# A change to a kernel

A Trainium2 kernel in raw Bass. Each change is traced through the code before it is run; then its result is given, and at the end why.

## The inputs

The reference program's inputs, by name, type and shape:

~~~text
x: float32 [16, 64, 256]
ctx_512: float32 [16, 64, 64]
L0_ffn_w_router: float32 [2, 256]
L0_ffn_w_fc: float32 [2, 1024, 256]
L0_ffn_w_proj: float32 [2, 256, 1024]
L1_xattn_Wq: float32 [256, 256]
L1_xattn_Wkv_expand: float32 [512, 64]
L1_xattn_Wout: float32 [256, 256]
L1_ffn_down_w: float32 [256, 128]
L1_ffn_down_b: float32 [128]
L1_ffn_up_w: float32 [128, 256]
L1_ffn_up_b: float32 [256]
L1_ffn_router_w: float32 [256, 8]
L1_ffn_router_b: float32 [8]
L1_ffn_shared_w1: float32 [128, 128]
L1_ffn_shared_b1: float32 [128]
L1_ffn_shared_w2: float32 [128, 128]
L1_ffn_shared_b2: float32 [128]
L1_ffn_core_w: float32 [256, 256]
L1_ffn_core_b: float32 [256]
L1_ffn_e0_w1: float32 [128, 128]
L1_ffn_e0_b1: float32 [128]
L1_ffn_e0_w2: float32 [128, 128]
L1_ffn_e0_b2: float32 [128]
L1_ffn_e1_w1: float32 [128, 256]
L1_ffn_e1_b1: float32 [256]
L1_ffn_e1_w2: float32 [256, 128]
L1_ffn_e1_b2: float32 [128]
L1_ffn_e2_w1: float32 [128, 384]
L1_ffn_e2_b1: float32 [384]
L1_ffn_e2_w2: float32 [384, 128]
L1_ffn_e2_b2: float32 [128]
L1_ffn_e3_w1: float32 [128, 512]
L1_ffn_e3_b1: float32 [512]
L1_ffn_e3_w2: float32 [512, 128]
L1_ffn_e3_b2: float32 [128]
L1_ffn_e4_w1: float32 [128, 128]
L1_ffn_e4_b1: float32 [128]
L1_ffn_e4_w2: float32 [128, 128]
L1_ffn_e4_b2: float32 [128]
L1_ffn_e5_w1: float32 [128, 256]
L1_ffn_e5_b1: float32 [256]
L1_ffn_e5_w2: float32 [256, 128]
L1_ffn_e5_b2: float32 [128]
L1_ffn_e6_w1: float32 [128, 384]
L1_ffn_e6_b1: float32 [384]
L1_ffn_e6_w2: float32 [384, 128]
L1_ffn_e6_b2: float32 [128]
L1_ffn_e7_w1: float32 [128, 512]
L1_ffn_e7_b1: float32 [512]
L1_ffn_e7_w2: float32 [512, 128]
L1_ffn_e7_b2: float32 [128]
~~~

## The kernel

This version passes the check below. Parts that the changes do not touch are left out, as marked.

~~~python
import concourse.bass as bass
from concourse import mybir
from contextlib import ExitStack
fp32 = mybir.dt.float32
bf16 = mybir.dt.bfloat16
u32 = mybir.dt.uint32
ALU = mybir.AluOpType
ACT = mybir.ActivationFunctionType
AX = mybir.AxisListType
P = 128
B, S, D = 16, 64, 256
TILES = B * S // P
# ... lines 13 to 17 left out
NH1, HD1 = 16, 16
# ... lines 19 to 27 left out
MASKED = -3.0e38
PARTS = 3
SLOTS = 6
# ... lines 31 to 73 left out
BANKS = {"S": 4, "H": 2, "Y": 2}
FILLS = {(part, s): "S" for part, names in (("attn0", "q k s p o n"), ("attn1", "kv k q s p o x w m n a r"),
# ... lines 76 to 91 left out
        for part, costs in COST.items()}
# ... lines 93 to 99 left out
    chains, after = [], {}
# ... lines 101 to 127 left out
        for part, n, first, second in (("ffn0", BLOCKS0, "u", "d"), ("ffn1", NCH1, "c", "w")):
# ... lines 129 to 144 left out
    chains, before = chains_and_orders()
# ... lines 146 to 188 left out
            if any(f not in finish for f in before.get(s, [])):
                continue
            if head and s[0][0] == "f" and s[2] == "v":
                continue
            if gelus and (s[0], s[2]) in EXPS and gelus[0] < GROUPS - 2:
                continue
            choices.append((s, c) + tried(s))
        now = max(free["pe"], min(x[2] for x in choices)) + SLACK
        s, c, _, ready, free = max((x for x in choices if x[2] <= now), key=lambda x: urgency(x[0]))
        plan.append(s)
        finish[s] = ready
        taken[c[0]] += 1
        if FILLS.get((s[0], s[2])):
            rings[FILLS[s[0], s[2]]].append(ready)
        if s[0][0] == "f" and s[2] in "vx":
            head = s if s[2] == "v" else None
    return plan
def mixed_network(nc: bass.Bass, x, ctx_in, ctxT, wr0, wf0, wp0, wq1, wkv1, wo1, down_w, down_b,
                  up_w, bias_rows, router_w, router_rows, core_w, w1, b1, w2, b2, out):
    ctx = ExitStack()
    with ctx:
        def sb(name, shape, dt):
            return ctx.enter_context(nc.sbuf_tensor(name, shape, dt))
        def ps(name, shape, dt):
            return ctx.enter_context(nc.psum_tensor(name, shape, dt))
        def sem(name):
            return ctx.enter_context(nc.semaphore(name))
        X = sb("X", [P, TILES, D], fp32)
        C = sb("C", [P, TILES, CTX], fp32)
        CT = sb("CT", [CTX, B * S], fp32)
        CD = sb("CD", [P, B, CTX], fp32)
        WR0 = sb("WR0", [P, DC, E0], fp32)
        WF0 = sb("WF0", [P, E0, DC, HID0], fp32)
        WP0 = sb("WP0", [P, E0, K0, D], fp32)
        WQ1 = sb("WQ1", [P, DC, D], fp32)
        WKV1 = sb("WKV1", [CTX, 2 * D], fp32)
        WO1 = sb("WO1", [P, DC, D], fp32)
        DW = sb("DW", [P, DC, L], fp32)
        DB = sb("DB", [P, 1], fp32)
        UW = sb("UW", [P, D], fp32)
        BR = sb("BR", [P, 2, D], fp32)
        RW = sb("RW", [P, DC, E1], fp32)
        RR = sb("RR", [P, 2, E1], fp32)
        CW = sb("CW", [P, DC, D], fp32)
        W1 = sb("W1", [P, NCH1, P], fp32)
        B1 = sb("B1", [P, NCH1], fp32)
        W2 = sb("W2", [P, NCH1, L], fp32)
        B2 = sb("B2", [P, E1 + 1], fp32)
        identf = sb("identf", [P, P], fp32)
# ... lines 238 to 244 stand in the diff
        rbias = sb("rbias", [P, E1], fp32)
        GB1 = sb("GB1", [P, NCH1], fp32)
        Y0s = sb("Y0s", [P, E1], fp32)
        Y0n = sb("Y0n", [P, E1], fp32)
        Cb = sb("Cb", [P, 1], fp32)
        stats = sb("stats", [P, 4, 6], fp32)
        mv = sb("mv", [P, 4, 2], fp32)
        vare = sb("vare", [P, 4], fp32)
        rstd = sb("rstd", [P, 4], fp32)
        MN = sb("MN", [P, 4, NH0], fp32)
        rec = sb("rec", [P, 4, NH0], fp32)
        Q = sb("Q", [P, 2, D], fp32)
        QR = sb("QR", [P, 2, D], fp32)
        QS = sb("QS", [P, 2, NH0, 64], bf16)
        KR = sb("KR", [P, 2, CTX], fp32)
        KS = sb("KS", [P, 2, NKV0, 64], bf16)
        QT = sb("QT", [P, 2, NH0 // 2, P], bf16)
        K2 = sb("K2", [P, 2, NKV0, 2, 2, S], bf16)
        PT = sb("PT", [P, 2, NH0 // 2, P], fp32)
        V2 = sb("V2", [P, 2, 2, NKV0, 2, 16], fp32)
        OT = QT[:, :, 0:8, :].bitcast(fp32).rearrange("p t (a b) s -> p t a (b s)", b=2)
        O0 = QR
        XA = sb("XA", [P, 2, D], fp32)
        XAT = sb("XAT", [P, 2, DC, P], fp32)
        R1 = sb("R1", [P, 2, D], fp32)
# ... lines 270 to 280 stand in the diff
        statsf = sb("statsf", [P, 2, 6], fp32)
        mvf = sb("mvf", [P, 2, 2], fp32)
        varef = sb("varef", [P, 2], fp32)
        rstdf = sb("rstdf", [P, 2], fp32)
        XN = sb("XN", [P, 2, D], fp32)
        XT0 = sb("XT0", [P, DC, GT], fp32)
        XT1 = sb("XT1", [P, DC, GT], fp32)
        lg = {part: sb(f"lg_{part}", [P, 2, E1], fp32) for part in ("ffn0", "ffn1")}
        pr = {part: sb(f"pr_{part}", [P, 2, E1], fp32) for part in ("ffn0", "ffn1")}
        lmax = {part: sb(f"lmax_{part}", [P, 2], fp32) for part in ("ffn0", "ffn1")}
        lsum = {part: sb(f"lsum_{part}", [P, 2], fp32) for part in ("ffn0", "ffn1")}
        G0 = sb("G0", [P, 2, E0], fp32)
        HH = sb("HH", [P, 2, 512], fp32)
        R0 = sb("R0", [P, 2, 512], fp32)
        A0 = sb("A0", [P, 2, 2, GT], fp32)
        top = sb("top", [P, 2, 8], fp32)
        topi = sb("topi", [P, 2, 8], u32)
        topf = sb("topf", [P, 2, 8], fp32)
        dlt = sb("dlt", [P, 2], fp32)
        ge = sb("ge", [P, 2], fp32)
        gk = sb("gk", [P, 2, 2], fp32)
        oh = sb("oh", [P, 2, E1], fp32)
        gate = sb("gate", [P, 2, E1], fp32)
        GR = sb("GR", [P, 2, E1], fp32)
        GS = sb("GS", [P, 2, 4, E1], bf16)
        GTT = sb("GTT", [32, GT], bf16)
        GX = sb("GX", [P, DC, GT], fp32)
        GH = sb("GH", [P, GT], fp32)
        A1, YS, YG = A0[:, :, 0, :], HH[:, :, 0:GT], R0[:, :, 0:GT]
        ACC = sb("ACC", [P, GT], fp32)
        bank = {n: [ps(f"{n}{i}", [P, 512], fp32) for i in range(k)] for n, k in BANKS.items()}
        plan = make_plan()
        BY_ACT = {("attn0", s) for s in "qpo"} | {("attn1", s) for s in "xqmpoa"}
        BY_ACT |= {("ffn0", "x"), ("ffn1", "x"), ("ffn1", "g"), ("ffn1", "d"), ("ffn1", "c")}
        READERS = ("act", "dve")
        full = {b: sem(f"{b}_full") for b in BANKS}
        free = {(b, r): sem(f"{b}_free_{r}") for b in BANKS for r in READERS}
        uses, order, reads = {}, {b: [] for b in BANKS}, dict.fromkeys(free, 0)
        for step in plan:
            b = FILLS.get((step[0], step[2]))
            if b:
                shared_expert = step[0] == "ffn1" and step[2] == "y" and step[3] == 0
                r = "act" if (step[0], step[2]) in BY_ACT or shared_expert else "dve"
                reads[b, r] += 1
                uses[step] = b, len(order[b]), free[b, r], reads[b, r]
                order[b].append(step)
        def at(*step):
            b, u, _, _ = uses[step]
            return bank[b][u % BANKS[b]]
        def read_out(eng, *step):
            _, _, done, n = uses[step]
            eng.wait_ge(done, n)
        def claim(eng, *step):
            b, u, _, _ = uses[step]
            if u >= BANKS[b]:
                read_out(eng, *order[b][u - BANKS[b]])
            return at(*step), full[b]
        def filled(eng, *step):
            b, u, done, _ = uses[step]
            eng.wait_ge(full[b], u + 1)
            return at(*step), done
        EXP0 = [x for x in plan if x[0] == "attn0" and x[2] == "e"]
        LN = [x for x in plan if x[2] == "v"]
        TURNS = [x for x in plan if x[0][0] == "f" and x[2] == "x"]
        LOGITS = [x for x in plan if x[0][0] == "f" and x[2] == "r"]
        ROUTES = [x for x in plan if (x[0], x[2]) in (("ffn0", "g"), ("ffn1", "e"))]
        ROUTED = {(x[0], x[1]): i + 1 for i, x in enumerate(ROUTES)}
        def block_used(eng, n):
            g, i = divmod(n, BLOCKS0)
            if i == BLOCKS0 - 1:
                filled(eng, "ffn0", g, "y", 1)
            else:
                eng.wait_ge(a0_used, g * (BLOCKS0 - 1) + i + 1)
        INNER = [k for k, (e, c) in enumerate(WORK) if c < CH1[e] - 1]
        def chunk_used(eng, n):
            g, i = divmod(n, NCH1)
            e, c = WORK[i]
            if i in INNER:
                eng.wait_ge(a1_used, g * len(INNER) + INNER.index(i) + 1)
            else:
                filled(eng, "ffn1", g, "y", EXPERTS.index(e))
        ld_x = [sem(f"ld_x{t}") for t in range(TILES)]
        ld_c = sem("ld_c")
        ld_cd = sem("ld_cd")
        ld_f0 = sem("ld_f0")
        ld_p0 = sem("ld_p0")
        ld_kv = sem("ld_kv")
        ld_qo = sem("ld_qo")
        ld_w1 = sem("ld_w1")
# ... lines 370 to 375 stand in the diff
        rstd_ready = sem("rstd_ready")
        qs_ready = sem("qs_ready")
        ks_ready = sem("ks_ready")
        exp_ready = sem("exp_ready")
        xa_ready = sem("xa_ready")
        kh_ready = sem("kh_ready")
        qs1_ready = sem("qs1_ready")
        ks1_ready = sem("ks1_ready")
        ms1_ready = sem("ms1_ready")
        xn_ready = sem("xn_ready")
        z_ready = sem("z_ready")
        e_ready = sem("e_ready")
        half_ready = sem("half_ready")
        a0_ready = sem("a0_ready")
        a0_used = sem("a0_used")
        a1_used = sem("a1_used")
        dlt_ready = sem("dlt_ready")
        ge_ready = sem("ge_ready")
        gs_ready = sem("gs_ready")
        gx_ready = sem("gx_ready")
        gb1_ready = sem("gb1_ready")
        ys_ready = sem("ys_ready")
        acc_ready = sem("acc_ready")
        stored = sem("stored")
        biased = sem("biased")
        dve_step = sem("dve_step")
        pool_step = sem("pool_step")
        def slot(part, t):
            return 2 * (part == "attn1") + t % 2
        def chain(eng, step):
            done = [0]
            def link(ins):
                done[0] += 1
                ins.then_inc(step, 1)
                eng.wait_ge(step, done[0])
            return link
        def run(handlers):
            for part, n, stage, i in plan:
                f = handlers.get((part, stage))
                if f:
                    f(n, i)
        def flat(ap):
            letters = "abcdefg"[:len(ap.shape) - 1]
            return ap.rearrange(f"p {' '.join(letters)} -> p ({' '.join(letters)})") if len(letters) > 1 else ap
        block = ctx.enter_context(nc.Block())
        SMALL = 9
        @block.sync
        def _(sp):
            def rows(t):
                sp.dma_start(X[:, t, :], x[t * P:(t + 1) * P, :]).then_inc(ld_x[t], 16)
            rows(0)
            sp.dma_start(C[:, :, :], ctx_in.rearrange("(t p) d -> p t d", p=P)).then_inc(ld_c, 16)
            rows(1)
            sp.dma_start(CT[:, :], ctxT).then_inc(ld_kv, 16)
            sp.dma_start(WKV1[:, :], wkv1).then_inc(ld_kv, 16)
            for half in range(2):
                sp.dma_start(CD[half * S:(half + 1) * S, :, :], ctx_in.rearrange("(b s) d -> s b d", s=S)
                             ).then_inc(ld_cd, 16)
            sp.dma_start(W2[:, :, :], w2).then_inc(ld_w2, 16)
            rows(2)
            rows(3)
            sp.dma_start(WR0[:, :, :], wr0).then_inc(ld_f0, 16)
            for e in range(E0):
                sp.dma_start(WF0[:, e, :, :], wf0[:, e, :, :]).then_inc(ld_f0, 16)
                sp.dma_start(WP0[:, e, :, :], wp0[:, e, :, :]).then_inc(ld_p0, 16)
            for t in range(4, TILES):
                rows(t)
            sp.dma_start(WQ1[:, :, :], wq1).then_inc(ld_qo, 16)
            sp.dma_start(WO1[:, :, :], wo1).then_inc(ld_qo, 16)
            sp.dma_start(W1[:, :, :], w1).then_inc(ld_w1, 16)
            for t in range(TILES):
                read_out(sp, "ffn1", t // 2, "o", t % 2)
                sp.dma_start(out[t * P:(t + 1) * P, :], X[:, t, :]).then_inc(stored, 16)
            sp.wait_ge(stored, 16 * TILES)
        @block.scalar
        def _(act):
            for dst, src in ((DW[:, :, :], down_w), (DB[:, :], down_b), (UW[:, :], up_w), (BR[:, :, :], bias_rows),
                             (RW[:, :, :], router_w), (RR[:, :, :], router_rows), (CW[:, :, :], core_w),
                             (B1[:, :], b1), (B2[:, :], b2)):
                act.dma_start(dst, src).then_inc(ld_small, 16)
            def evacuate(part, stage, dst, src):
                def f(n, i):
                    b, done = filled(act, part, n, stage, i)
                    nc.scalar.copy(dst(n, i), src(b, i)).then_inc(done, 1)
                return {(part, stage): f}
            def heads(b, rows, k):
                return b[:, :].bitcast(bf16)[0:rows, 0:k * P].rearrange("p (n c) -> p n c", c=P)
            h = {}
            h |= evacuate("attn0", "q", lambda t, i: QT[:, t % 2, 8 * i:8 * i + 8, :], lambda b, i: heads(b, P, 8))
            h |= evacuate("attn0", "p", lambda t, i: flat(PT[:, t % 2, 4 * i:4 * i + 4, :]), lambda b, i: b[:, :])
# ... lines 466 to 472 stand in the diff
            h |= evacuate("ffn0", "x", lambda g, i: flat(XT0[:, :, :]), lambda b, i: b[:, :])
            h |= evacuate("ffn1", "x", lambda g, i: flat(XT1[:, :, :]), lambda b, i: b[:, :])
            h |= evacuate("ffn1", "g", lambda g, i: GTT[:, :], lambda b, i: b[:, :].bitcast(bf16)[0:32, 0:GT])
            def values0(t):
                if t == 0:
                    act.wait_ge(ld_cd, 32)
                    act.wait_ge(v2_filled, 2)
                if t >= 2:
                    filled(act, "attn0", t - 2, "o", 0)
                for half in range(2):
                    rows = slice(half * S, (half + 1) * S)
                    nc.scalar.copy(V2[rows, t % 2, :, :, half, 0:HD0], CD[rows, 2 * t:2 * t + 2, :].rearrange(
                        "p b (k d) -> p b k d", d=HD0)).then_inc(v2_ready, 1)
            def exps0(t, c):
                read_out(act, "attn0", t, "s", c)
                e = flat(PT[:, t % 2, 4 * c:4 * c + 4, :])
                nc.scalar.activation(e, e, ACT.Exp, scale=HD0 ** -0.5).then_inc(exp_ready, 1)
                if c == 3:
                    values0(t)
            def probs1(t, c):
                b, done = filled(act, "attn1", t, "p", c)
                nc.scalar.activation(flat(PT1[:, t % 2, 8 * c:8 * c + 8, :]), b[:, :], ACT.Exp,
                                     scale=HD1 ** -0.5).then_inc(done, 1)
            def keys1(t, _):
                b, _ = filled(act, "attn1", t, "kv", 0)
                if t >= 2:
                    filled(act, "attn1", t - 2, "o", 1)
                key = b[:, 0:D].rearrange("p (h d) -> p h d", d=HD1)
                nc.scalar.copy(KQS[:, t % 2, :, 0, :], key).then_inc(kh_ready, 1)
                nc.scalar.copy(KQS[:, t % 2, :, 3, :], key).then_inc(kh_ready, 1)
                nc.scalar.copy(KQS[:, t % 2, :, 5, :], key).then_inc(kh_ready, 1)
                nc.scalar.copy(V1[:, t % 2, :, 0:HD1], b[:, D:2 * D].rearrange("p (h d) -> p h d", d=HD1)
                               ).then_inc(kh_ready, 1)
            def exps(which, e):
                def f(g, _):
                    act.wait_ge(z_ready, LOGITS.index((which, g, "r", 0)) + 1)
                    nc.scalar.activation(pr[which][:, :, 0:e], lg[which][:, :, 0:e], ACT.Exp).then_inc(e_ready, 1)
                return f
            def half(g, i):
                n = g * BLOCKS0 + i
                b, _ = filled(act, "ffn0", g, "u", i)
                if n >= 2:
                    read_out(act, "ffn0", (n - 2) // BLOCKS0, "u", (n - 2) % BLOCKS0)
                nc.scalar.activation(HH[:, n % 2, :], b[:, :], ACT.Copy, scale=0.5).then_inc(half_ready, 1)
            def top_exp(g, _):
                act.wait_ge(dlt_ready, g + 1)
                nc.scalar.activation(ge[:, :], dlt[:, :], ACT.Exp).then_inc(ge_ready, 1)
            def gelu_biases(g, _):
                act.wait_ge(ld_small, 16 * SMALL)
                nc.scalar.activation(GB1[:, :], B1[:, :], ACT.Gelu).then_inc(gb1_ready, 1)
            def inner(g, _):
# ... lines 524 to 526 left out
                nc.scalar.activation(flat(GX[:, :, :]), flat(XT1[:, :, :]), ACT.Gelu).then_inc(gx_ready, 1)
# ... lines 528 to 555 left out
        def _(pool):
            link = chain(pool, pool_step)
            nc.gpsimd.memset(mhalf[:, :], -0.5)
            nc.gpsimd.memset(flat(KS[:, :, :, :]), 0.0)
            def identity(m):
                link(nc.gpsimd.memset(m[:, :], 0.0))
                return nc.gpsimd.affine_select(out=m[:, :], in_=m[:, :], compare_op=ALU.not_equal, fill=1.0, base=0,
                                               pattern=[[-1, P]], channel_multiplier=1)
            link(identity(identb))
# ... lines 565 to 569 left out
                    pool.wait_ge(var_ready, i + 1)
                    nc.gpsimd.tensor_tensor(dst, src, mhalf[:, 0:dst.shape[1]], ALU.pow).then_inc(rstd_ready, 1)
                return f
            def keys0(t, _):
                if t == 0:
                    pool.wait_ge(ld_c, 16)
                if t >= 2:
                    filled(pool, "attn0", t - 2, "k", 0)
                key = C[:, t, :].rearrange("p (k d) -> p k d", d=HD0)
                rest = KR[:, t % 2, :].rearrange("p (k d) -> p k d", d=HD0)
                def column(s):
                    return KS[:, t % 2, :, s * HD0:(s + 1) * HD0]
                link(nc.gpsimd.tensor_copy(column(0), key))
                link(nc.gpsimd.tensor_tensor(rest, key, column(0), ALU.subtract))
                nc.gpsimd.tensor_copy(column(3), key)
                nc.gpsimd.tensor_copy(column(5), key)
                link(nc.gpsimd.tensor_copy(column(1), rest))
                nc.gpsimd.tensor_copy(column(4), rest)
                nc.gpsimd.tensor_tensor(column(2), rest, column(1), ALU.subtract).then_inc(ks_ready, 1)
            def keys1(t, _):
                read_out(pool, "attn1", t, "kv", 0)
                rest = R1[:, t % 2, :].rearrange("p (h d) -> p h d", d=HD1)
                link(nc.gpsimd.tensor_scalar(KQS[:, t % 2, :, 1, :], rest, 1.0, 0.0, ALU.mult, ALU.add))
                nc.gpsimd.tensor_scalar(KQS[:, t % 2, :, 4, :], rest, 1.0, 0.0, ALU.mult, ALU.add)
                nc.gpsimd.tensor_tensor(KQS[:, t % 2, :, 2, :], rest, KQS[:, t % 2, :, 1, :], ALU.subtract
                                        ).then_inc(ks1_ready, 1)
            def biases(g, _):
                if g == 0:
                    pool.wait_ge(ld_small, 16 * SMALL)
                    link(nc.gpsimd.tensor_tensor(BR[:, 0, :], BR[:, 0, :], BR[:, 1, :], ALU.add))
                pool.wait_ge(xn_ready, 2 * TURNS.index(("ffn1", g, "x", 0)) + 2)
                for t in (2 * g, 2 * g + 1):
                    nc.gpsimd.tensor_tensor(X[:, t, :], X[:, t, :], BR[:, 0, :], ALU.add).then_inc(biased, 1)
            def square(g, i):
                n = g * BLOCKS0 + i
                read_out(pool, "ffn0", g, "u", i)
                if n >= 2:
                    block_used(pool, n - 2)
                nc.gpsimd.tensor_tensor(flat(A0[:, n % 2, :, :]), R0[:, n % 2, :], R0[:, n % 2, :], ALU.mult
                                        ).then_inc(a0_ready, 1)
            def first(t, i):
                norm("attn0")(t, i)
                keys0(t, i)
                if t != 1:
                    return
                link(nc.gpsimd.memset(flat(V2[:, :, :, :, :, :]), 0.0))
                for half in range(2):
                    ones = nc.gpsimd.memset(V2[half * S:(half + 1) * S, :, :, :, half, HD0:HD0 + 1].rearrange(
                        "p t b k c -> p (t b k) c"), 1.0)
# ... lines 619 to 632 stand in the diff
                for b in range(2):
                    rows = slice(b * S, (b + 1) * S)
                    link(nc.gpsimd.affine_select(out=maskS[rows, :], in_=maskS[rows, :], compare_op=ALU.is_ge,
                                                 fill=MASKED, base=0, pattern=[[-1, S]], channel_multiplier=1))
                    link(nc.gpsimd.affine_select(out=maskT[rows, :], in_=maskT[rows, :], compare_op=ALU.is_ge,
# ... lines 638 to 643 stand in the diff
        def _(dve):
            link = chain(dve, dve_step)
            def setup():
                nc.vector.memset(V1[:, :, :, HD1 + 1:32], 0.0)
                nc.vector.memset(V1[:, :, :, HD1:HD1 + 1], 1.0)
                link(nc.vector.memset(GS[:, :, 3, :].bitcast(u32), 0))
            def variance(part):
                def f(n, _):
                    one = part[0] == "a"
                    tiles = [n] if one else [2 * n, 2 * n + 1]
                    if part == "attn0":
                        dve.wait_ge(ld_x[n], 16)
                    j = slot(part, n)
                    st = [stats[:, j, :]] if one else [statsf[:, k, :] for k in range(2)]
                    m = [mv[:, j, :]] if one else [mvf[:, k, :] for k in range(2)]
                    for k, t in enumerate(tiles):
                        link(nc.vector.bn_stats(st[k], X[:, t, :]))
                    for k, t in enumerate(tiles):
                        link(nc.vector.bn_aggr(m[k], st[k]))
                    src, dst = (mv[:, j:j + 1, 1], vare[:, j:j + 1]) if one else (mvf[:, :, 1], varef[:, :])
                    nc.vector.tensor_scalar(dst, src, EPS, None, ALU.add).then_inc(var_ready, 1)
                return f
            def normed(part, n, k, t, dst):
                j = slot(part, n)
                m, r = (mv[:, j, 0:1], rstd[:, j:j + 1]) if part[0] == "a" else (mvf[:, k, 0:1], rstdf[:, k:k + 1])
                return nc.vector.tensor_scalar(dst, X[:, t, :], m, r, ALU.subtract, ALU.mult)
            def wait_rstd(part, n):
                dve.wait_ge(rstd_ready, LN.index((part, n, "v", 0)) + 1)
            def queries0(t, _):
                wait_rstd("attn0", t)
                link(normed("attn0", t, 0, t, Q[:, t % 2, :]))
                if t >= 2:
                    filled(dve, "attn0", t - 2, "q", 1)
                q = Q[:, t % 2, :].rearrange("p (h d) -> p h d", d=HD0)
                rest = QR[:, t % 2, :].rearrange("p (h d) -> p h d", d=HD0)
                s = QS[:, t % 2, :, 0:SLOTS * HD0].rearrange("p h (s d) -> p h s d", d=HD0)
                link(nc.vector.tensor_copy(s[:, :, 0:3, :], q.unsqueeze(2).to_broadcast([P, NH0, 3, HD0])))
                link(nc.vector.tensor_tensor(rest, q, s[:, :, 0, :], ALU.subtract))
                link(nc.vector.tensor_copy(s[:, :, 3:5, :], rest.unsqueeze(2).to_broadcast([P, NH0, 2, HD0])))
                nc.vector.tensor_tensor(s[:, :, 5, :], rest, s[:, :, 3, :], ALU.subtract).then_inc(qs_ready, 1)
            def blocks0(t, _):
                b, done = filled(dve, "attn0", t, "k", 0)
                for half in range(2):
                    rows = slice(half * S, (half + 1) * S)
                    ins = nc.vector.tensor_copy(K2[rows, t % 2, :, :, half, :], b[:, :].bitcast(bf16)[rows, :].rearrange(
                        "p (k b t) -> p k b t", k=NKV0, b=2))
                    if half == 0:
                        link(ins)
                ins.then_inc(done, 1)
            def scores_less_max0(t, c):
# ... lines 694 to 696 left out
                scores = b[:, :].rearrange("p (h t) -> p h t", t=S)
                least = MN[:, slot("attn0", t), 8 * c:8 * c + 8]
                link(nc.vector.tensor_reduce(least, scores, AX.X, ALU.max, negate=True))
                nc.vector.tensor_tensor(flat(PT[:, t % 2, 4 * c:4 * c + 4, :]).rearrange("p (h t) -> p h t", t=S), scores,
                                        least.unsqueeze(2).to_broadcast([P, 8, S]), ALU.add).then_inc(done, 1)
            def largest1(t, c):
                b, done = filled(dve, "attn1", t, "s", c)
                nc.vector.tensor_reduce(MN[:, slot("attn1", t), 8 * c:8 * c + 8],
                                        b[:, :].rearrange("p (h t) -> p h t", t=S), AX.X, ALU.max, negate=True
                                        ).then_inc(done, 1)
            def shifts1(t, _):
                read_out(dve, "attn1", t, "s", 1)
                m, s = MN[:, slot("attn1", t), 0:NH1], MS1[:, t % 2, :, :]
                link(nc.vector.tensor_copy(s[:, 0, :], m))
                nc.vector.tensor_tensor(s[:, 1, :], m, s[:, 0, :], ALU.subtract).then_inc(ms1_ready, 1)
            def result0(t, _):
# ... lines 713 to 715 left out
                link(nc.vector.tensor_tensor(O0[:, t % 2, :].rearrange("p (h d) -> p h d", d=HD0), N[:, :, 0:HD0],
                                             rec[:, slot("attn0", t), :].unsqueeze(2).to_broadcast([P, NH0, HD0]), ALU.mult))
# ... lines 718 to 725 left out
            def keys1(t, _):
# ... lines 727 to 730 left out
                nc.vector.tensor_tensor(R1[:, t % 2, :].rearrange("p (h d) -> p h d", d=HD1),
                                        b[:, 0:D].rearrange("p (h d) -> p h d", d=HD1), KQS[:, t % 2, :, 0, :],
# ... lines 733 to 738 left out
            def queries1(t, _):
                b, done = filled(dve, "attn1", t, "w", 0)
                filled(dve, "attn1", t, "k", 1)
                q = b[:, 0:D].rearrange("p (h d) -> p h d", d=HD1)
                rest = R1[:, t % 2, :].rearrange("p (h d) -> p h d", d=HD1)
                s = KQS[:, t % 2, :, :, :]
                link(nc.vector.tensor_copy(s[:, :, 0:3, :], q.unsqueeze(2).to_broadcast([P, NH1, 3, HD1])))
                nc.vector.tensor_tensor(rest, q, s[:, :, 0, :], ALU.subtract).then_inc(done, 1)
                read_out(dve, "attn1", t, "w", 0)
                link(nc.vector.tensor_copy(s[:, :, 3:5, :], rest.unsqueeze(2).to_broadcast([P, NH1, 2, HD1])))
                nc.vector.tensor_tensor(s[:, :, 5, :], rest, s[:, :, 3, :], ALU.subtract).then_inc(qs1_ready, 1)
            def turned_keys1(t, i):
                b, done = filled(dve, "attn1", t, "k", i)
                nc.vector.tensor_copy(KT1[:, t % 2, 8 * i:8 * i + 8, :],
                                      b[:, :].bitcast(bf16)[0:96, :].rearrange("p (n c) -> p n c", c=P)).then_inc(done, 1)
            def divide1(t, _):
                b, done = filled(dve, "attn1", t, "n", 0)
                N = b[:, :].rearrange("p (h x) -> p h x", x=32)
                link(nc.vector.reciprocal(rec[:, slot("attn1", t), 0:NH1], N[:, :, HD1]))
                nc.vector.tensor_tensor(O1[:, t % 2, :].rearrange("p (h d) -> p h d", d=HD1), N[:, :, 0:HD1],
                                        rec[:, slot("attn1", t), 0:NH1].unsqueeze(2).to_broadcast([P, NH1, HD1]), ALU.mult
# ... lines 760 to 764 left out
            def rows(part):
# ... lines 766 to 773 left out
            def less_max(which, e):
                link(nc.vector.tensor_reduce(lmax[which][:, :], lg[which][:, :, 0:e], AX.X, ALU.max))
                nc.vector.tensor_tensor(lg[which][:, :, 0:e], lg[which][:, :, 0:e], lmax[which][:, :].unsqueeze(2).to_broadcast([P, 2, e]),
                                        ALU.subtract).then_inc(z_ready, 1)
            def softmax(which, g, e):
# ... lines 779 to 781 left out
                link(nc.vector.tensor_tensor(pr[which][:, :, 0:e], pr[which][:, :, 0:e], lsum[which][:, :].unsqueeze(2).to_broadcast([P, 2, e]),
# ... lines 783 to 807 left out
            def logits1(g, _):
# ... lines 809 to 812 left out
                nc.vector.tensor_tensor(lg["ffn1"][:, :, :], b[:, 0:2 * E1].rearrange("p (t e) -> p t e", e=E1),
                                        rbias[:, :].unsqueeze(1).to_broadcast([P, 2, E1]), ALU.add).then_inc(done, 1)
                read_out(dve, "ffn1", g, "r", 0)
                less_max("ffn1", E1)
            def two_largest(g, _):
                softmax("ffn1", g, E1)
                if g == 0:
                    dve.wait_ge(pool_const, 1)
# ... lines 821 to 873 left out
            def first(t, i):
                if t == 0:
                    nc.vector.memset(QS[:, :, :, SLOTS * HD0:64], 0.0)
                    for half in range(2):
                        link(nc.vector.memset(K2[half * S:(half + 1) * S, :, :, :, 1 - half, :], 0.0))
# ... lines 879 to 883 left out
            run({("attn0", "v"): first, ("attn0", "ln"): first_queries, ("attn0", "k"): blocks0,
# ... lines 885 to 888 left out
                 ("ffn0", "v"): variance("ffn0"), ("ffn0", "ln"): rows("ffn0"), ("ffn0", "r"): logits0,
                 ("ffn0", "g"): gates0, ("ffn0", "u"): leaky, ("ffn0", "y"): result_ffn0,
                 ("ffn1", "v"): variance("ffn1"), ("ffn1", "ln"): rows("ffn1"), ("ffn1", "r"): logits1,
# ... lines 892 to 894 left out
        def _(pe):
            def mm(o, a, b, start=True, stop=True, shared=False):
                return nc.tensor.matmul(o, a, b, start=start, stop=stop, skip_group_check=shared)
            def turn_queries0(t, i):
# ... lines 899 to 901 left out
                for p in range(8):
                    pair_ = 8 * i + p
                    ins = nc.tensor.transpose(b[:, :].bitcast(bf16)[:, p * P:(p + 1) * P],
                                              flat(QS[:, t % 2, 2 * pair_:2 * pair_ + 2, :]), identb[:, :])
                ins.then_inc(done, 1)
            def turn_keys0(t, _):
                b, done = claim(pe, "attn0", t, "k", 0)
                pe.wait_ge(ks_ready, t + 1)
                for kv in range(NKV0):
                    for half in range(2):
                        ins = nc.tensor.transpose(b[:, :].bitcast(bf16)[half * S:(half + 1) * S, kv * P:(kv + 1) * P],
                                                  KS[:, t % 2, kv, :], identb[:, :])
                ins.then_inc(done, 1)
            def scores0(t, c):
# ... lines 916 to 919 left out
                for i in range(4):
                    pair_ = 4 * c + i
                    for bt in range(2):
                        ins = mm(b[bt * S:(bt + 1) * S, i * P:(i + 1) * P], QT[:, t % 2, pair_, bt * S:(bt + 1) * S],
                                 flat(K2[:, t % 2, pair_ // 2, bt, :, :]))
                ins.then_inc(done, 1)
            def turn_probs0(t, c):
                b, done = claim(pe, "attn0", t, "p", c)
                pe.wait_ge(exp_ready, EXP0.index(("attn0", t, "e", c)) + 1)
                if t == 0 and c == 0:
                    pe.wait_ge(pool_const, 1)
# ... lines 931 to 933 left out
            def values0(t, _):
# ... lines 935 to 938 left out
                for kh in range(2):
                    for bt in range(2):
                        for k4 in range(4):
                            kv = 4 * kh + k4
                            ins = mm(o[32 * k4:32 * k4 + 32, kh, :, bt, :], flat(V2[:, t % 2, bt, kv, :, :]),
                                     PT[:, t % 2, 2 * kv:2 * kv + 2, bt * S:(bt + 1) * S])
                ins.then_inc(done, 1)
            def turn_back(part, src):
                def f(t, _):
                    b, done = claim(pe, part, t, "n", 0)
                    read_out(pe, part, t, "o", 0 if part == "attn0" else 1)
                    for i in range(4):
                        o = src[:, t % 2, i]
                        o = o if len(o.shape) == 2 else flat(o)
                        ins = nc.tensor.transpose(b[:, i * P:(i + 1) * P], o, identf[:, :])
                    ins.then_inc(done, 1)
                return f
            def turn_two(stage, src, wait):
                def f(t, _):
                    b, done = claim(pe, "attn1", t, stage, 0)
                    wait(t)
                    for dc in range(DC):
                        ins = nc.tensor.transpose(b[:, dc * P:(dc + 1) * P], src[:, t % 2, dc * P:(dc + 1) * P], identf[:, :])
                    ins.then_inc(done, 1)
                return f
            def project(stage, src, w, before):
                def f(t, _):
                    b, done = claim(pe, "attn1", t, stage, 0)
                    read_out(pe, "attn1", t, before, 0)
                    if t == 0:
                        pe.wait_ge(ld_qo, 16 * 2)
                    for dc in range(DC):
                        ins = mm(b[:, 0:D], src[:, t % 2, dc, :], w[:, dc, :], start=(dc == 0), stop=(dc == DC - 1))
                    ins.then_inc(done, 1)
                return f
            def keys_values1(t, _):
                b, done = claim(pe, "attn1", t, "kv", 0)
                if t == 0:
                    pe.wait_ge(ld_kv, 16 * 2)
                mm(b[:, :], CT[:, t * P:(t + 1) * P], WKV1[:, :]).then_inc(done, 1)
            def turn_heads1(stage, src, ready):
                def f(t, i):
                    b, done = claim(pe, "attn1", t, stage, i)
                    if i == 0:
                        pe.wait_ge(ready, t + 1)
                    for h in range(8):
                        ins = nc.tensor.transpose(b[:, :].bitcast(bf16)[0:96, h * P:(h + 1) * P],
                                                  flat(src[:, t % 2, 8 * i + h, :, :]), identb[:, :])
                    ins.then_inc(done, 1)
                return f
            def scores1(t, c):
                b, done = claim(pe, "attn1", t, "s", c)
                read_out(pe, "attn1", t, "k", c)
                read_out(pe, "attn1", t, "q", c)
                mm(b[:, :], identb[:, :], maskS[:, :].unsqueeze(1).to_broadcast([P, 8, S]), stop=False, shared=True)
                for h in range(8):
                    for bt in range(2):
                        rows = slice(bt * S, (bt + 1) * S)
                        ins = mm(b[rows, h * S:(h + 1) * S], QT1[:, t % 2, 8 * c + h, rows], KT1[:, t % 2, 8 * c + h, rows],
                                 start=False, shared=True)
                ins.then_inc(done, 1)
# ... lines 1000 to 1018 stand in the diff
                if bt == 0:
                    read_out(pe, "attn1", t, "p", 1)
                rows = slice(bt * S, (bt + 1) * S)
                for hq in range(4):
                    for h4 in range(4):
                        h = 4 * hq + h4
                        ins = mm(b[32 * h4:32 * h4 + 32, hq * S:(hq + 1) * S], V1[rows, t % 2, h, :], PT1[rows, t % 2, h, :])
                ins.then_inc(done, 1)
            def turn_rows(part):
                def f(g, _):
                    b, done = claim(pe, part, g, "x", 0)
                    i = TURNS.index((part, g, "x", 0))
                    for k in range(2):
                        pe.wait_ge(xn_ready, 2 * i + k + 1)
                        for dc in range(DC):
                            ins = nc.tensor.transpose(b[:, dc * GT + k * P:dc * GT + (k + 1) * P],
                                                      XN[:, k, dc * P:(dc + 1) * P], identf[:, :])
                    ins.then_inc(done, 1)
                return f
            def route(part, xt, w, e):
                def f(g, _):
                    b, done = claim(pe, part, g, "r", 0)
                    read_out(pe, part, g, "x", 0)
                    if g == 0:
                        pe.wait_ge(*((ld_f0, 16 * 3) if part == "ffn0" else (ld_small, 16 * SMALL)))
                    for k in range(2):
                        for dc in range(DC):
                            ins = mm(b[:, k * e:(k + 1) * e], xt[:, dc, k * P:(k + 1) * P], w[:, dc, :],
                                     start=(dc == 0), stop=(dc == DC - 1))
                    ins.then_inc(done, 1)
                return f
            def up0(g, i):
                b, done = claim(pe, "ffn0", g, "u", i)
                e, c0 = divmod(2 * i, K0)
                for c in range(2):
                    for dc in range(DC):
                        ins = mm(b[:, c * GT:(c + 1) * GT], WF0[:, e, dc, (c0 + c) * P:(c0 + c + 1) * P], XT0[:, dc, :],
                                 start=(dc == 0), stop=(dc == DC - 1))
                ins.then_inc(done, 1)
            def down0(g, i):
                n = g * BLOCKS0 + i
                e, c0 = divmod(2 * i, K0)
                if i == 0:
                    for k in range(2):
                        claim(pe, "ffn0", g, "y", k)
                    if g == 0:
                        pe.wait_ge(ld_p0, 16 * 2)
                pe.wait_ge(a0_ready, n + 1)
                for k in range(2):
                    for c in range(2):
                        ins = mm(at("ffn0", g, "y", k)[:, e * D:(e + 1) * D], A0[:, n % 2, c, k * P:(k + 1) * P],
# ... lines 1070 to 1074 left out
            def turn_gates(g, _):
                b, done = claim(pe, "ffn1", g, "g", 0)
                pe.wait_ge(gs_ready, g + 1)
                for k in range(2):
                    ins = nc.tensor.transpose(b[:, :].bitcast(bf16)[0:32, k * P:(k + 1) * P], flat(GS[:, k, :, :]),
                                              identb[:, :])
                ins.then_inc(done, 1)
            def narrow(g, _):
                b, done = claim(pe, "ffn1", g, "d", 0)
                for dc in range(DC):
                    ins = mm(b[:, 0:GT], DW[:, dc, :], XT1[:, dc, :], start=(dc == 0), stop=(dc == DC - 1))
                ins.then_inc(done, 1)
            def zero_row(g, i):
# ... lines 1088 to 1091 left out
                for e in (2 * i, 2 * i + 1):
                    for c in range(CH1[e]):
                        ch = FIRST1[e] + c
                        ins = mm(b[:, e % 2:e % 2 + 1], W2[:, ch, :], GB1[:, ch:ch + 1], start=(c == 0), stop=(c == CH1[e] - 1))
                ins.then_inc(done, 1)
            def up1(g, i):
# ... lines 1098 to 1103 left out
                mm(b[:, 0:GT], W1[:, FIRST1[e] + c, :], GH[:, :]).then_inc(done, 1)
            def down1(g, i):
# ... lines 1106 to 1108 left out
                if c == 0:
# ... lines 1110 to 1112 left out
                    if e < E1:
                        mm(b[:, GT:2 * GT], selG[:, e, :], GTT[:, :])
                last_c = c == CH1[e] - 1
                ins = mm(at(*y)[:, 0:GT], W2[:, FIRST1[e] + c, :], A1[:, (g * NCH1 + i) % 2, :], start=(c == 0), stop=last_c)
                ins.then_inc(full["Y"] if last_c else a1_used, 1)
            def widen(g, k):
# ... lines 1119 to 1121 left out
                for dc in range(DC):
                    mm(b[:, 0:D], GX[:, dc, k * P:(k + 1) * P], CW[:, dc, :], start=(dc == 0), stop=False)
                if k == 0:
                    pe.wait_ge(acc_ready, g + 1)
                mm(b[:, 0:D], ACC[:, k * P:(k + 1) * P], UW[:, :], start=False).then_inc(done, 1)
# ... lines 1127 to 1142 left out
def kernel(**inputs):
# ... lines 1144 to 1152 left out
    arrays = {
        "x": a["x"].reshape(B * S, D),
        "ctx_in": a["ctx_512"].reshape(B * S, CTX),
        "ctxT": a["ctx_512"].reshape(B * S, CTX).T,
# ... lines 1157 to 1180 left out
    args.append(nc.dram_tensor("out_dram", (B * S, D), fp32, kind="ExternalOutput").ap())
    mixed_network(nc, *args)
    r = run(nc, [feed], core_ids=[0])
    return r.results[0]["out_dram"].reshape(B, S, D)
~~~

## The check

Each version is built for the chip and then run in the instruction-level simulator with its race detector on. The run must end, and the outputs must be finite and agree with the reference within bounds. A version can fail by a data race, a semaphore race, a deadlock, NaN or inf, wrong values, a read of memory that it has not written, or a refusal by the build. The simulator fills memory that was never written with NaN and refuses most reads of bytes that still belong to an earlier tile. The race detector takes semaphore waits and drains, with what follows from them, as order. Queue order serves between TensorE's matmuls and transposes, except in the row-tile case below; on another engine it does not order a compute instruction's write after an earlier compute instruction's read, whatever the distance. It also counts as data races, when nothing orders them, two engines on one PSUM bank and 32-partition quadrant, reads included; two matmuls from different row tiles of one tiling mode into one bank and quadrant; and two Pool instructions in which different Q7 cores both read or both write the same 16 partitions, the cores being counted from each operand's start partition. A wait on an engine's compute instruction covers its earlier compute instructions. Most reads of SBUF or PSUM bytes last written under another tensor's name are refused, padding included.

## Change 1, to the kernel above

~~~diff
--- before.py
+++ after.py
@@ -238,7 +238,6 @@
         identb = sb("identb", [P, P], bf16)
         maskS = sb("maskS", [P, S], bf16)
         maskT = sb("maskT", [P, S], bf16)
-        sel = sb("sel", [32, NH1, S], bf16)
         selG = sb("selG", [32, E1, P], bf16)
         iota8 = sb("iota8", [P, E1], fp32)
         mhalf = sb("mhalf", [P, 2], fp32)
@@ -270,11 +269,13 @@
         KQS = sb("KQS", [P, 2, NH1, SLOTS, HD1], bf16)
         V1 = sb("V1", [P, 2, NH1, 32], fp32)
         QT1_OT1 = sb("QT1_OT1", [P, 2, NH1, P], bf16)
-        KT1 = sb("KT1", [SLOTS * HD1, 2, NH1, P], bf16)
+        KT1_sel = sb("KT1", [P, 2, NH1, P], bf16)
         MS1 = sb("MS1", [P, 2, 2, NH1], bf16)
-        MT1 = sb("MT1", [32, 2, P], bf16)
         PT1 = sb("PT1", [P, 2, NH1, S], fp32)
         QT1 = QT1_OT1[0:SLOTS * HD1, :, :, :]
+        KT1 = KT1_sel[0:SLOTS * HD1, :, :, :]
+        MT1 = QT1_OT1[SLOTS * HD1:P, :, :, :]
+        sel = KT1_sel[SLOTS * HD1:P, :, :, :]
         OT1 = QT1_OT1[:, :, 0:8, :].bitcast(fp32).rearrange("p t (a b) s -> p t a b s", b=2)
         O1 = XA
         O1T = R1[:, :, :].rearrange("p t (c r) -> p t c r", r=P)
@@ -370,6 +371,7 @@
         ld_w2 = sem("ld_w2")
         ld_small = sem("ld_small")
         pool_const = sem("pool_const")
+        sel_ready = sem("sel_ready")
         v2_filled = sem("v2_filled")
         v2_ready = sem("v2_ready")
         var_ready = sem("var_ready")
@@ -466,7 +468,8 @@
             h |= evacuate("attn0", "o", lambda t, i: flat(OT[:, t % 2, :, :]), lambda b, i: b[:, :])
             h |= evacuate("attn1", "x", lambda t, i: flat(XAT[:, t % 2, :, :]), lambda b, i: b[:, 0:D])
             h |= evacuate("attn1", "q", lambda t, i: QT1[:, t % 2, 8 * i:8 * i + 8, :], lambda b, i: heads(b, 96, 8))
-            h |= evacuate("attn1", "m", lambda t, i: MT1[:, t % 2, :], lambda b, i: b[:, :].bitcast(bf16)[0:32, 0:P])
+            h |= evacuate("attn1", "m", lambda t, i: MT1[:, t % 2, :, :],
+                          lambda b, i: b[:, :].bitcast(bf16)[SLOTS * HD1:P, 0:P].unsqueeze(1).to_broadcast([32, NH1, P]))
             h |= evacuate("attn1", "o", lambda t, i: OT1[:, t % 2, :, i, :],
                           lambda b, i: b[:, 0:256].rearrange("p (h s) -> p h s", s=S))
             h |= evacuate("attn1", "a", lambda t, i: flat(O1T[:, t % 2, :, :]), lambda b, i: b[:, 0:D])
@@ -619,14 +622,10 @@
                     ones.then_inc(v2_filled, 1)
                     pool.wait_ge(v2_filled, half + 1)
                 link(identity(identf))
-                for m in (maskS, maskT, sel):
+                for m in (maskS, maskT):
                     nc.gpsimd.memset(flat(m[tuple(slice(None) for _ in m.shape)]), 0.0)
                 link(nc.gpsimd.memset(selG[:, :, :], 0.0))
                 for part in range(PARTS):
-                    if part < 2:
-                        link(nc.gpsimd.affine_select(out=sel[:, :, :], in_=sel[:, :, :], compare_op=ALU.not_equal,
-                                                     fill=1.0, base=-NH1 * part, pattern=[[-1, NH1], [0, S]],
-                                                     channel_multiplier=1))
                     link(nc.gpsimd.affine_select(out=selG[:, :, :], in_=selG[:, :, :], compare_op=ALU.not_equal,
                                                  fill=1.0, base=-E1 * part, pattern=[[-1, E1], [0, P]],
                                                  channel_multiplier=1))
@@ -638,6 +637,15 @@
                                                  fill=MASKED, base=0, pattern=[[1, S]], channel_multiplier=-1))
                 nc.gpsimd.iota(iota8[:, :], pattern=[[1, E1]], base=0, channel_multiplier=0,
                                allow_small_or_imprecise_dtypes=True).then_inc(pool_const, 1)
+                for k in range(2):
+                    link(nc.gpsimd.memset(flat(sel[:, k, :, :]).bitcast(u32), 0))
+                    for part in range(2):
+                        ones = nc.gpsimd.affine_select(out=sel[:, k, :, :], in_=sel[:, k, :, :], compare_op=ALU.not_equal,
+                                                       fill=1.0, base=-NH1 * part, pattern=[[-1, NH1], [0, P]],
+                                                       channel_multiplier=1)
+                        if part == 0:
+                            link(ones)
+                    ones.then_inc(sel_ready, 1)
             run({("attn0", "v"): first, ("attn1", "v"): norm("attn1"), ("ffn0", "v"): norm("ffn0"),
                  ("ffn1", "v"): norm("ffn1"), ("attn1", "kv"): keys1, ("ffn1", "d"): biases, ("ffn0", "u"): square})
         @block.vector
@@ -1000,19 +1008,20 @@
             def turn_shifts1(t, _):
                 b, done = claim(pe, "attn1", t, "m", 0)
                 pe.wait_ge(ms1_ready, t + 1)
-                nc.tensor.transpose(b[:, :].bitcast(bf16)[0:32, 0:P], flat(MS1[:, t % 2, :, :]), identb[:, :]
+                nc.tensor.transpose(b[:, :].bitcast(bf16)[SLOTS * HD1:P, 0:P], flat(MS1[:, t % 2, :, :]), identb[:, :]
                                     ).then_inc(done, 1)
             def probs1(t, c):
                 b, done = claim(pe, "attn1", t, "p", c)
+                if t < 2 and c == 0:
+                    pe.wait_ge(sel_ready, t + 1)
                 if c == 0:
                     read_out(pe, "attn1", t, "m", 0)
                 mm(b[:, :], identb[:, :], maskT[:, :].unsqueeze(1).to_broadcast([P, 8, S]), stop=False, shared=True)
                 for h in range(8):
                     for bt in range(2):
                         rows = slice(bt * S, (bt + 1) * S)
-                        o = b[rows, h * S:(h + 1) * S]
-                        mm(o, sel[:, 8 * c + h, :], MT1[:, t % 2, rows], start=False, shared=True)
-                        ins = mm(o, KT1[:, t % 2, 8 * c + h, rows], QT1[:, t % 2, 8 * c + h, rows], start=False, shared=True)
+                        ins = mm(b[rows, h * S:(h + 1) * S], KT1_sel[:, t % 2, 8 * c + h, rows],
+                                 QT1_OT1[:, t % 2, 8 * c + h, rows], start=False, shared=True)
                 ins.then_inc(done, 1)
             def values1(t, bt):
                 b, done = claim(pe, "attn1", t, "o", bt)
~~~

### Trace

1. The hunks, in order.
- `sel` [32, NH1, S] is removed.
- `KT1` becomes rows 0:96 of `KT1_sel` [128, 2, 16, 128]; `sel` is its rows 96:128; `MT1` becomes rows 96:128 of `QT1_OT1`, which `OT1` also aliases.
- New semaphore `sel_ready`.
- The ScalarE "m" evacuation reads PSUM partitions 96:128 and writes `MT1[:, t % 2, :, :]`, broadcast over 16 heads.
- The Pool memset loop loses `sel`; the two `sel` selects and their `link` waits go.
- Pool fills `sel[:, k]` for k = 0, 1 after `iota` and increments `sel_ready`.
- `turn_shifts1` transposes into partitions 96:128; `probs1` waits on `sel_ready` and runs one 128-row matmul per (h, bt) instead of two.

2. Space. `SLOTS * HD1` = 96. `KT1` took 2·16·128·2 = 8192 bytes a partition and still does. `sel` (2048 bytes) and `MT1` (512 bytes) leave. The total shrinks.

3. The shortened memset loop. It now runs `maskS`, `maskT`, then `link(nc.gpsimd.memset(selG...))`. That wait covers the earlier Pool instructions, so both masks are zero before their selects. The removed links stood before each `selG` select; each of those is still preceded by a link, either the memset's or the previous select's.

4. The new Pool block, run by hand.
- k = 0: memset linked; part 0 select linked; part 1 select increments `sel_ready` to 1.
- k = 1: the memset follows with no wait on the k = 0 part 1 select; memset and part 0 are linked; part 1 raises `sel_ready` to 2.
- Each instruction carries one increment: part 0 gets `pool_step`, and `ones` after the loop is part 1.
- Do the unordered neighbours conflict? The k = 0 select touches free bytes 0:4096, the k = 1 memset bytes 4096:8192. Both start at partition 96, so partitions 96–111 count as core 0 and 112–127 as core 1 in both. The same core writes the same partitions.
- The memset as u32 is 1024 words at a 4096-byte offset, aligned.

5. The neighbour before the block. `iota` writes `iota8[:, :]` from partition 0 and increments `pool_const`; the printed lines show no Pool wait on it. The next instruction is `memset(flat(sel[:, 0]))` from partition 96. Are these two ordered? The link after the memset comes too late to separate them. Counting from each start partition, `iota` writes partitions 96–111 with core 6 and 112–127 with core 7, while the memset writes 96–111 with core 0 and 112–127 with core 1. Different Q7 cores write the same 16 partitions with nothing between. The Trainium skill, GPSIMD Engine Reference, states that consecutive Pool instructions are no barrier between cores. The check's rule is stated in partitions, and names no condition on shared bytes. The passing code agrees with that reading: the mask selects on `rows` 64:128 are each linked, and `pool.wait_ge(v2_filled, half + 1)` follows each half memset of `V2` before `identity(identf)` writes from partition 0. The old `sel` started at partition 0, like its neighbours. This pair is a race under the rule on every schedule, met in `first` at t = 1.

6. The neighbour after the block. The k = 1 part 1 select reads and writes partitions 96–127 as cores 0 and 1, and Pool does not wait on `sel_ready`. The next Pool handler, by the plan, is `norm`, `keys1`, `biases` or `square`; all read and write from partition 0. Their waits are `var_ready` or `read_out`, which reach `sel_ready` = 2 only through `probs1` at t = 1, later. A second pair of the same kind is likely; the plan order is left out.

7. `sel_ready` waits. PE waits for 1 at t = 0, c = 0 and for 2 at t = 1, c = 0. Both increments come from one engine in order. t = 0 reads slot 0, filled by k = 0; t = 1 reads slot 1; t = 2 to 7 reuse them, and `turned_keys1` writes only rows 0:96. `probs1` no longer leans on `pool_const` for `sel`; `maskT` precedes `sel_ready` on Pool, so it is covered as well. No cycle: the Pool block waits only on `pool_step`.

8. Values. The select fills 1.0 where p − 16·part − h = 0, with p taken relative to the operand's start, as the mask selects on rows 64:128 with `base=0` need. So `sel[p, k, h, :]` is 1 at p = h and p = 16 + h. `MS1[:, t % 2]` flattens to 32 columns, high part then remainder; the transpose gives row r, token column. For h = 3, bt = 1: lhsT `KT1_sel[:, slot, 3, 64:128]`, rhs `QT1_OT1[:, slot, 3, 64:128]`; rows 96:128 contribute MT1[3, q] + MT1[19, q], the same shift as before. The contraction is 128 rows; the output sits at partition 0 or 64. The arithmetic holds.

9. The transpose into 96:128. The output has 32 partitions starting at 96, a legal column position, with 128 bf16 columns at unit step from byte 0. `turn_probs0`'s neighbours already write `o[32 * k4:32 * k4 + 32]` with k4 = 3. The ScalarE copy reads [32, 16, 128] with a zero step and writes the same partitions, after `filled`. Only ScalarE reads that bank.

10. `MT1` against `OT1`. `OT1` covers all 128 partitions, heads 0:8, so it now overlaps `MT1` in slot t % 2; both sit under the name `QT1_OT1`.
- "o" of t after `probs1` reads: the copy waits `filled(act, "o", i)`, which follows `values1`, whose bt = 0 waits `read_out("p", 1)`. Closed.
- "m" of t after `turn_back` of t − 2 reads `OT1`: "q" of t already overwrote rows 0:96 of those bytes under `filled("q")`, so that PE fill follows "n" of t − 2; "m" follows "s", which follows `read_out("q", c)`. The `full` wait on PE covers the earlier transposes.
- "m" of t after `probs1` of t − 2: those matmuls precede "n" of t − 2, so the same chain closes it.
- First read: at t = 0 and 1 "m" writes all 16 heads before `read_out(pe, "attn1", t, "m", 0)`. `turn_back` reads rows 96:128 after both "o" copies rewrite them.

11. Weighing. Space, values, first reads, the alias and the semaphore counts close on printed lines. The `iota` and `sel` memset pair does not: adjacent on Pool, unordered, different cores on partitions 96–127, on every schedule and early in the run. The unwaited last select ranks second. A build refusal of the broadcast copy is a small residual chance. The forecast is a data race on Pool.

Verdict before the run: it fails with a data race (chance of passing: 14 in 100).

### Result

The version failed with a data race.

~~~text
RaceCondition: Serialization hazard (Pool instruction with Q7 core 6 writing SBUF partitions 96-111 then Pool instruction with Q7 core 0 writing SBUF partitions 96-111): the earlier instruction is Pool instruction #41 and engine Pool is only synchronized with Pool instructions through #40 when the current instruction issues; two Q7 cores both reading, or both writing, the same 16 SBUF partitions at the same time can corrupt data and hang the Pool engine (seen on trn2 hardware). Make the Pool engine wait for the earlier instruction's completion before it issues the current one.
Earlier instruction:
I-1083 :  PL Iota wait:S[pool_step]>=19 out=[dt.float32@iota8_set:[[8, 128], [1, 8]]] pattern=[[1, 8]] base=0 channel_multiplier=0  update:S[pool_const]++1
Current instruction:
I-1084 :  PL Memset out=[dt.uint32@KT1_set+196608:[[2048, 32], [1, 1024]]] mode=Const constant=0  update:S[pool_step]++1
~~~

## Trying a fix

Step 5 found this pair: `iota` (#41, core 6) and the u32 memset (core 0) on partitions 96-111, with Pool synchronized through #40. A wait on `pool_const` must separate them; step 6's unwaited last select likewise needs a wait on `sel_ready`.

~~~diff
--- before.py
+++ after.py
@@ -638,4 +638,5 @@
                 nc.gpsimd.iota(iota8[:, :], pattern=[[1, E1]], base=0, channel_multiplier=0,
                                allow_small_or_imprecise_dtypes=True).then_inc(pool_const, 1)
+                pool.wait_ge(pool_const, 1)
                 for k in range(2):
                     link(nc.gpsimd.memset(flat(sel[:, k, :, :]).bitcast(u32), 0))
@@ -647,4 +648,5 @@
                             link(ones)
                     ones.then_inc(sel_ready, 1)
+                    pool.wait_ge(sel_ready, k + 1)
             run({("attn0", "v"): first, ("attn1", "v"): norm("attn1"), ("ffn0", "v"): norm("ffn0"),
                  ("ffn1", "v"): norm("ffn1"), ("attn1", "kv"): keys1, ("ffn1", "d"): biases, ("ffn0", "u"): square})
~~~

Pool now waits for `iota` before the first memset, and for each slot's last select before the next memset or handler, so both core shifts are ordered. Each wait counts increments Pool has already issued, so neither can deadlock, and no space or increment is added. The remaining risk is a fault hidden so far: the broadcast copy, the transpose at partition 96 or the `MT1` overlap with `OT1`. The trace's chains for these look sound. Chance of passing: 86 in 100.

The patched version passed the check.

The run confirms that waiting for `iota` clears the reported race and that nothing else fails the check; the patched version was not run on a chip. It is a cure and keeps the whole change. It gives up overlap of Pool's issue with `iota` and the last selects. The `sel_ready` wait at k = 0 is more order than the core rule needs, as step 4 shows. No run tested the `pool_const` wait alone, so the need for the `sel_ready` wait at k = 1 is argued from the code and from the left-out plan order, not shown by a run.

## Why change 1 failed

The deciding rule comes from the check and the message: different Q7 cores may not both write the same 16 partitions unordered, whether or not they share bytes. In the passing kernel `iota` ended the block and no instruction starting at partition 96 stood behind it. The message says this overlap can corrupt data and hang Pool on trn2.

The trace in hindsight. Step 5 decided it. Step 3 says that the removed links stood before each `selG` select; under `if part < 2` they stood before the first two of the three. Step 6 leaves `first` at t of 2 or more, with its `keys0`, out of its list of next handlers, and its waits are not all `var_ready` or `read_out`: `biases` waits on `ld_small` and `xn_ready`, and `square` also calls `block_used`. Step 6 rested on the left-out plan order; the patched version does not have that second fault, since it waits `sel_ready` = 2 after the last select. Step 10's claim that the "q" fill follows "n" of t − 2 rested on left-out lines. The patched version keeps the broadcast copy, the transpose into 96:128 and the `OT1` alias, so the build accepts them and the check finds them clean.

To carry over. When a change adds or moves a Pool instruction, removes a wait between two, or changes the partition at which an operand starts, count Q7 cores from each operand's start for it and for every Pool instruction before or after it that no wait separates from it. Where different cores both write or both read the same 16 partitions, look for a Pool wait that covers the earlier one, or a Pool drain, between the two, even if the tensors differ.
